# A change to a kernel

A Trainium2 kernel in Tile for eight cores. Each change is traced through the code before it is run; then its result is given, and at the end why.

## The inputs

From the reference program:

~~~python
kernel_name = 'mk_adaln_d1_jaxref_r4_0b277d'
~~~

The reference program's inputs, by name, type and shape, before any split over the cores:

~~~text
L0_attn_x: bfloat16 [2, 2048, 256]
L0_attn_W_q: bfloat16 [256, 256]
L0_attn_b_q: bfloat16 [256]
L0_attn_W_k: bfloat16 [256, 256]
L0_attn_b_k: bfloat16 [256]
L0_attn_W_v: bfloat16 [256, 256]
L0_attn_b_v: bfloat16 [256]
L0_attn_W_o: bfloat16 [256, 256]
L0_attn_b_o: bfloat16 [256]
L0_attn_W_s: bfloat16 [256, 256]
L0_ffn_router_w: bfloat16 [256, 8]
L0_ffn_router_b: bfloat16 [8]
L0_ffn_w1: bfloat16 [8, 256, 1024]
L0_ffn_b1: bfloat16 [8, 1024]
L0_ffn_w2: bfloat16 [8, 1024, 256]
L0_ffn_b2: bfloat16 [8, 256]
L0_c: bfloat16 [2, 256]
L0_wmod: bfloat16 [256, 1536]
~~~

## The kernel

This version passes the check below. Parts that the changes do not touch are left out, as marked.

~~~python
import concourse.bass as bass
import concourse.tile as tile
from concourse import mybir
from concourse.masks import make_identity
from concourse.libnrt import PhysicalAddress, get_dma_mask_from_physical, logical_to_physical_core_id
from concourse.kernels.custom_comms.mesh import tile_mesh_alltoall_device, tile_mesh_allgather_device
BF = mybir.dt.bfloat16
HF = mybir.dt.float16
F32 = mybir.dt.float32
I32 = mybir.dt.int32
U32 = mybir.dt.uint32
A = mybir.AluOpType
ACT = mybir.ActivationFunctionType
X = mybir.AxisListType.X
GRP = [list(range(8))]
CENTER = 4.0
OFF = 4.0
NS = 512
RN = 512 ** 0.5
WARM = 14
FORCE = 0.5
ROUNDS = 5
NP = 4
n4 = 4 // NP
def input_shard_spec():
    hd = ("core_b", "hbm")
    return {
        "L0_attn_W_s": (None, hd),
        "L0_attn_W_k": (None, hd),
        "L0_attn_W_v": (None, hd),
        "L0_attn_b_k": (hd,),
    }
def kernel(tc, ins, outs):
    nc = tc.nc
    out = outs[0]
    ins = {k: v[tuple(slice(None) for _ in v.shape)] for k, v in ins.items()}
    x = ins["L0_attn_x"]
    pid = nc.partition_id()
    bat = pid // 4
    st = tc.sbuf_pool(name="static", bufs=1)
    with st as st, nc.allow_non_contiguous_dma("small strided loads"), nc.allow_low_precision("bf16 compute"):
        body(tc, nc, ins, out, x, pid, bat, st)
def body(tc, nc, ins, out, x, pid, bat, st):
    V, S, G, T, SP = nc.vector, nc.scalar, nc.gpsimd, nc.tensor, nc.sync
    def tl(shape, dt, name):
        return st.tile(shape, dt, name=name)
# ... lines 47 to 54 left out
    S.dma_start(out=cTb[:, :, 0], in_=ins["L0_c"][bass.ds(bat, 1), :].rearrange("b (kt k) -> k (b kt)", k=128))
# ... lines 56 to 62 left out
    S.dma_start(out=ws[:], in_=ins["L0_attn_W_s"].rearrange("(kt k) n -> k kt n", k=128))
    wk = tl([128, 2, 64], BF, "wk")
    G.dma_start(out=wk[:], in_=ins["L0_attn_W_k"].rearrange("(kt k) n -> k kt n", k=128))
    wv = tl([128, 2, 64], BF, "wv")
    SP.dma_start(out=wv[:], in_=ins["L0_attn_W_v"].rearrange("(kt k) n -> k kt n", k=128))
    bkr = tl([1, 64], BF, "bkr")
    SP.dma_start(out=bkr[:], in_=ins["L0_attn_b_k"].unsqueeze(0))
    bq = tl([128, 2], BF, "bq")
    SP.dma_start(out=bq[:], in_=ins["L0_attn_b_q"].rearrange("(kt k) -> k kt", k=128))
    SP.dma_start(out=x_sb[:, :, 2, :], in_=xb[:, :, 2, :])
    SP.dma_start(out=x_sb[:, :, 3, :], in_=xb[:, :, 3, :])
    SP.dma_start(out=cT[:].rearrange("k b t -> k (b t)"), in_=ins["L0_c"].rearrange("b (kt k) -> k (b kt)", k=128))
    ET = mybir.EngineType
# ... lines 76 to 78 left out
    make_identity(nc, identf[:])
    identb = tl([128, 128], BF, "identb")
    G.tensor_copy(out=identb[:], in_=identf[:])
    identh = tl([128, 128], HF, "identh")
    G.tensor_copy(out=identh[:], in_=identf[:])
# ... lines 84 to 104 left out
    for h in range(4):
        r = slice(32 * h, 32 * h + 16)
        G.memset(maskA[r, 32 * h:32 * h + 16], 0.5 / NS)
        G.memset(maskB[r, h:h + 1], 1.0)
# ... lines 109 to 117 left out
    QT = tl([128, 4, 512], HF, "QT")
    KT = tl([128, 4, 512], HF, "KT")
# ... lines 120 to 123 left out
    recv = tl([128, 4, 8, 64], HF, "recv")
    modr = tl([128, 1024], F32, "modr")
    x1 = tl([128, 4, 256], F32, "x1")
    def silu(dst, src, shape, nm):
        e = tl(shape, F32, nm + "_e")
        S.activation(out=e[:], in_=src, func=ACT.Exp, scale=-1.0)
        V.tensor_scalar(out=e[:], in0=e[:], scalar1=1.0, scalar2=None, op0=A.add)
        V.reciprocal(out=e[:], in_=e[:])
        V.tensor_tensor(out=dst, in0=src, in1=e[:], op=A.mult)
    ap = tc.alloc_tile_pool(name="ap", bufs=1, space=bass.MemoryType.PSUM)
    asb = tc.alloc_tile_pool(name="asb", bufs=2)
    def ps2(name):
        return ap.tile([128, 2, 512], F32, name=name, tag="s", bufs=3)
    mp = [ap, 1]
    def misc(shape, dt, name):
        return mp[0].tile(shape, dt, name=name, tag="misc", bufs=mp[1])
    def accb(shape, dt, name):
        return ap.tile(shape, dt, name=name, tag="acc", bufs=1)
    pw = misc([128, 512], F32, "pw")
    def keep_warm(n):
        for _ in range(n):
            T.matmul(pw[:], lhsT=warm[:, 0:128], rhs=warm[:], start=True, stop=True)
    scb = tl([128, 2, 1], HF, "scb")
    sc2 = tl([128, 2, 2], HF, "sc2")
# ... lines 148 to 152 left out
    def bn(i):
        st6 = asb.tile([128, 4, 6], F32, name="st6")
        for jj in range(4):
            V.bn_stats(out=st6[:, jj, :], in_=x_sb[:, jj, i, :])
            yield
        for jj in range(4):
            V.bn_aggr(out=mv[:, i, jj, :], in_=st6[:, jj, :])
        yield
    def run(*gens):
        for g in gens:
            for _ in g:
                pass
    def nrsqrt(y, v, shape, nm, iters):
        t = asb.tile(shape, F32, name=nm + "t", tag=nm + "t")
        V.tensor_scalar(out=t[:].bitcast(I32), in0=v.bitcast(I32), scalar1=1, scalar2=None, op0=A.logical_shift_right)
        V.tensor_scalar(out=y.bitcast(I32), in0=t[:].bitcast(I32), scalar1=-1.0, scalar2=1597463007.0, op0=A.mult, op1=A.add)
        for _ in range(iters):
            V.scalar_tensor_tensor(out=t[:], in0=v, scalar=0.5, in1=y, op0=A.mult, op1=A.mult)
            V.tensor_tensor(out=t[:], in0=t[:], in1=y, op=A.mult)
            V.scalar_tensor_tensor(out=y, in0=t[:], scalar=-1.5, in1=y, op0=A.add, op1=A.mult)
    def rst(i, n):
        if i < 2:
            S.activation(out=rstd[:, i:i + n, :], in_=mv[:, i:i + n, :, 1], func=ACT.Sqrt, bias=epsb[:])
            yield
            V.reciprocal(out=rstd[:, i:i + n, :], in_=rstd[:, i:i + n, :])
        else:
            ve = asb.tile([128, 2, 4], F32, name="ve4")
            V.tensor_scalar(out=ve[:], in0=mv[:, i:i + n, :, 1], scalar1=1e-5, scalar2=None, op0=A.add)
            nrsqrt(rstd[:, i:i + n, :], ve[:], [128, n, 4], "ln1", 2)
        V.scalar_tensor_tensor(out=nmr[:, i:i + n, :], in0=mv[:, i:i + n, :, 0], scalar=-1.0, in1=rstd[:, i:i + n, :], op0=A.mult, op1=A.mult)
        yield
    def xnorm(i, jj, eng):
        if eng is S:
            S.activation(out=xn[:, i, jj, :], in_=x_sb[:, jj, i, :], func=ACT.Identity, scale=rstd[:, i, jj:jj + 1], bias=nmr[:, i, jj:jj + 1])
        else:
            eng.tensor_scalar(out=xn[:, i, jj, :], in0=x_sb[:, jj, i, :], scalar1=mv[:, i, jj, 0:1], scalar2=rstd[:, i, jj:jj + 1], op0=A.subtract, op1=A.mult)
    def qproj(i, pq, eng):
        for kt in range(2):
            T.matmul(pq, lhsT=wqx[:, kt, :], rhs=hT[:, kt, i, :], start=kt == 0, stop=kt == 1)
        qo = QT0[:, i, :].rearrange("p (s q j) -> p j s q", s=8, j=4)
        pqv = pq.rearrange("p (j s q) -> p j s q", s=8, j=4)
        if eng is S:
            S.activation(out=qo, in_=pqv, func=ACT.Identity, bias=bqc[:])
        else:
            V.tensor_scalar(out=qo, in0=pqv, scalar1=bqc[:], scalar2=None, op0=A.add)
    def kproj(i, pk):
        for kt in range(2):
            T.matmul(pk, lhsT=wkv[:, kt, 0:128], rhs=hT[:, kt, i, :], start=kt == 0, stop=kt == 1)
        S.activation(out=KT[:, i, :], in_=pk, func=ACT.Identity, bias=bkc[:])
    def vmm(i):
        pv = ps2("pv")
        pvv = pv[:].rearrange("p a (b c) -> p (a b) c", b=2)
        for jj in range(4):
            for kt in range(2):
                T.matmul(pvv[:, jj, 0:192], lhsT=hT[:, kt, i, jj * 128:(jj + 1) * 128], rhs=wkv[:, kt, :], start=kt == 0, stop=kt == 1)
        return pvv
    def vxevac(i, pvv):
        S.copy(out=Vx[:, 4 * i:4 * i + 4, :, 0:16], in_=pvv[:, :, 128:192].rearrange("p t (h d) -> p t h d", h=4))
    def qshift(i, getp):
        pz = getp([128, 512], F32, "pz")
        T.matmul(pz[:], lhsT=Mb[:], rhs=QT0[:, i, :], start=True, stop=True)
        P = asb.tile([128, 512], HF, name="P")
        V.scalar_tensor_tensor(out=P[:], in0=pz[:], scalar=1.0 / 64, in1=QT0[:, i, :], op0=A.mult, op1=A.mult)
        yield
        pe2 = getp([128, 4, 16], F32, "pe2")
        for qt in range(4):
            T.matmul(pe2[:, qt, 0:4], lhsT=P[:, qt * 128:(qt + 1) * 128], rhs=onesS[:], start=True, stop=True)
            T.matmul(pe2[:, qt, 4:12], lhsT=QT0[:, i, qt * 128:(qt + 1) * 128], rhs=kb8[:], start=True, stop=True)
        m16 = asb.tile([128, 4, 8], F32, name="m16")
        V.tensor_copy(out=m16[:], in_=pe2[:, :, 4:12])
        va = asb.tile([128, 4, 4], F32, name="va")
        V.tensor_tensor(out=va[:], in0=m16[:, :, 0:4], in1=m16[:, :, 0:4], op=A.mult)
        V.scalar_tensor_tensor(out=va[:], in0=pe2[:, :, 0:4], scalar=64.0, in1=va[:], op0=A.mult, op1=A.subtract)
        V.tensor_scalar(out=va[:], in0=va[:], scalar1=1e-12, scalar2=1e30, op0=A.max, op1=A.min)
        y = asb.tile([128, 4, 4], F32, name="y_")
        if i == 0:
            S.activation(out=y[:], in_=va[:], func=ACT.Sqrt)
        else:
            nrsqrt(y[:], va[:], [128, 4, 4], "sd", 1)
        V.scalar_tensor_tensor(out=m16[:, :, 0:4], in0=m16[:, :, 0:4], scalar=-OFF, in1=m16[:, :, 4:8], op0=A.add, op1=A.add)
        if i == 0:
            V.scalar_tensor_tensor(out=sh[:, :, :, 16], in0=y[:], scalar=-CENTER, in1=m16[:, :, 0:4], op0=A.mult, op1=A.subtract)
        else:
            V.scalar_tensor_tensor(out=y[:], in0=y[:], scalar=CENTER, in1=va[:], op0=A.mult, op1=A.mult)
            V.tensor_tensor(out=sh[:, :, :, 16], in0=y[:], in1=m16[:, :, 0:4], op=A.subtract)
        yield
        yield
        psh = getp([128, 512], F32, "psh")
        for qt in range(4):
            T.matmul(psh[:, qt * 128:(qt + 1) * 128], lhsT=sh[:, qt, :, :].rearrange("p h c -> p (h c)"), rhs=identh[:], start=True, stop=True)
        V.tensor_tensor(out=QT[:, i, :], in0=psh[:], in1=QT0[:, i, :], op=A.add)
    def kvfill(i):
        pt = misc([128, 2, 512], HF, "ptf")
        for jj in range(4):
            for kt in range(2):
                T.transpose(pt[:, kt, jj * 128:(jj + 1) * 128], xn[:, i, jj, kt * 128:(kt + 1) * 128], identh[:])
        for kt in range(2):
            V.tensor_scalar(out=hT[:, kt, i, :], in0=pt[:, kt, :], scalar1=sacol[:, 2 + kt:3 + kt], scalar2=sacol[:, kt:kt + 1], op0=A.mult, op1=A.add)
        yield
        pk = misc([128, 512], F32, "pkf")
        for kt in range(2):
            T.matmul(pk[:], lhsT=wkv[:, kt, 0:128], rhs=hT[:, kt, i, :], start=kt == 0, stop=kt == 1)
        V.tensor_scalar(out=KT[:, i, :], in0=pk[:], scalar1=bkc[:], scalar2=None, op0=A.add)
        yield
        pv = misc([128, 4, 64], F32, "pvf")
        for jj in range(4):
            for kt in range(2):
                T.matmul(pv[:, jj, :], lhsT=hT[:, kt, i, jj * 128:(jj + 1) * 128], rhs=wkv[:, kt, 128:192], start=kt == 0, stop=kt == 1)
        V.tensor_copy(out=Vx[:, 4 * i:4 * i + 4, :, 0:16], in_=pv[:].rearrange("p t (h d) -> p t h d", h=4))
        yield
    wqT = tl([128, 2, 256], HF, "wqT")
    wqx = tl([128, 2, 128], HF, "wqx")
    bqc = tl([128, 1], F32, "bqc")
    bkc = tl([128, 1], F32, "bkc")
    wsf = [wsx[:, ct, :, :].rearrange("p h d -> p (h d)") for ct in range(2)]
    if True:
        keep_warm(WARM)
        run(bn(0))
        silu(scb[:], cTb[:], [128, 2, 1], "sb1")
        S.activation(out=nmr[0:1, 3, 0:1], in_=epsb[0:1, :], func=ACT.Sqrt)
        ptr = ps2("ptr")
        ptrb = ptr[:].rearrange("p a b -> p (a b)").bitcast(BF)[:, 0:512].rearrange("p (a b) -> p a b", a=2)
        for kt in range(2):
            for mt in range(2):
# ... lines 277 to 281 left out
        G.tensor_copy(out=brow[:, :, 0:16], in_=bkr[:].rearrange("p (h d) -> p h d", h=4))
        G.tensor_copy(out=wsx[:, :, :, 0:16], in_=ws[:].rearrange("p k (h d) -> p k h d", h=4))
        G.tensor_copy(out=wkv[:, :, 0:128].rearrange("p k (h d) -> p k h d", h=4)[:, :, :, 0:16],
                      in_=wk[:].rearrange("p k (h d) -> p k h d", h=4))
        G.tensor_copy(out=wkv[:, :, 128:192], in_=wv[:])
# ... lines 287 to 290 left out
        sah = tl([128, 2], HF, "sah")
        run(rst(0, 1))
        for jj in range(4):
            xnorm(0, jj, S if jj % 2 else V)
        V.tensor_copy(out=sacol[:, 0:2], in_=psm[:, 0:2])
        V.tensor_scalar(out=sacol[:, 2:4], in0=psm[:, 2:4], scalar1=1.0, scalar2=None, op0=A.add)
        for kt in range(2):
            G.tensor_scalar(out=wkd[:, kt, :], in0=wkv[:, kt, 0:128], scalar1=sacol[:, 2 + kt:3 + kt], scalar2=RN, op0=A.mult, op1=A.mult)
        G.tensor_copy(out=sah[:], in_=sacol[:, 0:2])
        S.copy(out=wqT[:], in_=ptrb)
        keep_warm(2)
        pt0 = [ps2("pt0")[:, 0, 0:256].bitcast(HF), accb([128, 256], F32, "pt0")[:].bitcast(HF)]
        for kt in range(2):
            for jj in range(4):
                T.transpose(pt0[kt][:, jj * 128:(jj + 1) * 128], xn[:, 0, jj, kt * 128:(kt + 1) * 128], identh[:])
        b1_, b2_ = bn(1), bn(2)
        next(b1_)
        next(b1_)
        S.activation(out=hT[:, 0, 0, :], in_=pt0[0], func=ACT.Identity, scale=sacol[:, 2:3], bias=sacol[:, 0:1])
        V.tensor_scalar(out=hT[:, 1, 0, :], in0=pt0[1], scalar1=sacol[:, 3:4], scalar2=sacol[:, 1:2], op0=A.mult, op1=A.add)
        run(b1_)
        psw = ps2("psw")
        for rt in range(2):
            for ct in range(2):
                T.matmul(psw[:, 0, rt * 128:(rt + 1) * 128], lhsT=wqT[:, ct, rt * 128:(rt + 1) * 128], rhs=wsf[ct], start=ct == 0, stop=ct == 1)
        for ct in range(2):
            T.matmul(psw[:, 1, 0:1], lhsT=wsf[ct], rhs=bq[:, ct:ct + 1], start=ct == 0, stop=ct == 1)
        T.matmul(psw[:, 1, 1:2], lhsT=brow[:].rearrange("p h d -> p (h d)"), rhs=one1[:], start=True, stop=True)
        for kt in range(2):
            T.matmul(psw[0:1, 1, 128:256], lhsT=sah[:, kt:kt + 1], rhs=wkv[:, kt, 0:128], start=kt == 0, stop=kt == 1)
        S.mul(out=wqx[:], in_=psw[:, 0, 0:256].rearrange("p (a b) -> p a b", a=2), mul=0.25)
        S.mul(out=bqc[:], in_=psw[:, 1, 0:1], mul=0.25)
        V.tensor_scalar(out=pm[:], in0=pi[:], scalar1=31, scalar2=None, op0=A.bitwise_and)
        V.tensor_scalar(out=e16[:], in0=pm[:], scalar1=16.0, scalar2=None, op0=A.is_equal)
        V.tensor_tensor(out=bkc[:], in0=psw[:, 1, 1:2], in1=e16[:], op=A.add)
        V.tensor_scalar(out=kb8[:, 4:8], in0=maskB[:], scalar1=psw[:, 1, 1:2], scalar2=None, op0=A.mult)
        V.tensor_scalar(out=krow[:], in0=psw[0:1, 1, 128:256], scalar1=RN, scalar2=None, op0=A.mult)
        r1 = rst(1, 1)
        next(r1)
        pv0 = vmm(0)
        p0 = ps2("p0")
        qproj(0, p0[:, 0, :], V)
        S.copy(out=Kx[:, 0:4, :], in_=pv0[:, :, 0:128])
        vxevac(0, pv0)
        nt = NS // 128
        pm2 = accb([128, 512], F32, "pm2")
        for kt in range(2):
            T.matmul(pm2[:, 0:128], lhsT=wkd[:, kt, :], rhs=wkd[:, kt, :], start=kt == 0, stop=False)
        T.matmul(pm2[:, 0:128], lhsT=krow[:], rhs=krow[:], start=False, stop=False)
        for t in range(nt):
            T.matmul(pm2[:, 0:128], lhsT=Kx[:, t, :], rhs=Kx[:, t, :], start=False, stop=t == nt - 1)
        T.matmul(pm2[:, 128:129], lhsT=krow[:], rhs=rone[:], start=True, stop=False)
        for t in range(nt):
            T.matmul(pm2[:, 128:129], lhsT=Kx[:, t, :], rhs=Vx[:, t, 0, 16:17], start=False, stop=t == nt - 1)
        V.tensor_tensor(out=Mb[:], in0=pm2[:, 0:128], in1=maskA[:], op=A.mult)
        V.tensor_scalar(out=kb8[:, 0:4], in0=maskB[:], scalar1=pm2[:, 128:129], scalar2=0.5 / NS, op0=A.mult, op1=A.mult)
        next(r1)
        xnorm(1, 1, G)
        xnorm(1, 3, G)
        g0 = qshift(0, lambda sh_, dt, nm: accb(sh_, dt, nm))
        next(g0)
        kproj(0, p0[:, 1, :])
        xnorm(1, 0, V)
        next(g0)
        keep_warm(5)
        xnorm(1, 2, V)
        run(g0)
        kv1 = kvfill(1)
        next(kv1)
        silu(sc2[:], cT[:], [128, 2, 2], "sb2")
        pg = tl([128, 1], I32, "pg")
        V.tensor_scalar(out=pg[:], in0=pi[:], scalar1=15, scalar2=None, op0=A.bitwise_and)
        gcol = tl([128, 1], F32, "gcol")
        V.tensor_scalar(out=gcol[:], in0=pg[:], scalar1=1.0, scalar2=None, op0=A.add)
        iof = tl([128, 128], F32, "iof")
        G.iota(iof[:], [[1, 128]], base=0, channel_multiplier=0, allow_small_or_imprecise_dtypes=True)
        ioh = tl([128, 128], HF, "ioh")
        G.tensor_copy(out=ioh[:], in_=iof[:])
        maskG = tl([128, 16], HF, "maskG")
        V.tensor_scalar(out=maskG[:], in0=iof[:, 1:17], scalar1=gcol[:], scalar2=None, op0=A.is_equal)
        run(b2_, bn(3))
        run(rst(2, 2))
        for jj in range(4):
            xnorm(2, jj, G if jj == 0 else V)
        for jj in range(4):
            xnorm(3, jj, G)
    manual.__exit__(None, None, None)
    SP.dma_start(out=wmod[:, :, 512:1536], in_=wmr[:, :, 512:1536])
    xresb = tl([128, 4, 256], BF, "xresb")
    for b in range(2):
        xo = x[b, :, :].rearrange("(s p i) d -> s p i d", s=8, i=4)
        SP.dma_start(out=xresb[64 * b:64 * b + 64, :, :], in_=xo[bass.ds(pid, 1), :, :, :].rearrange("o p i d -> (o p) i d"))
    allo = tl([128, NP, 8, n4 * 256], BF, "allo")
    wo = tl([128, 4, 256], BF, "wo")
    G.memset(wo[:], 0.0)
    for h in range(4):
        SP.dma_start(out=wo[32 * h:32 * h + 16, :, :], in_=ins["L0_attn_W_o"].rearrange("(g h d) n -> h d g n", g=4, h=4)[h, :, :, :])
    won = tl([128, 2, 256], BF, "won")
    SP.dma_start(out=won[:], in_=ins["L0_attn_W_o"].rearrange("(kt k) n -> k kt n", k=128))
    bvc = tl([128, 2], BF, "bvc")
    SP.dma_start(out=bvc[:], in_=ins["L0_attn_b_v"].rearrange("(kt k) -> k kt", k=128))
    bor = tl([1, 256], BF, "bor")
    SP.dma_start(out=bor[:], in_=ins["L0_attn_b_o"].unsqueeze(0))
    rw = tl([128, 2, 8], BF, "rw")
    SP.dma_start(out=rw[:], in_=ins["L0_ffn_router_w"].rearrange("(kt k) e -> k kt e", k=128))
    rwf = tl([128, 2, 8], F32, "rwf")
    rb = tl([1, 8], BF, "rb")
    SP.dma_start(out=rb[:], in_=ins["L0_ffn_router_b"].unsqueeze(0))
    rbf = tl([1, 8], F32, "rbf")
    G.tensor_copy(out=rwf[:], in_=rw[:])
    G.tensor_copy(out=rbf[:], in_=rb[:])
    b1r = tl([64, 128], BF, "b1r")
    SP.dma_start(out=b1r[:], in_=ins["L0_ffn_b1"].rearrange("e (m k) -> (e m) k", k=128))
    b2 = tl([128, 8, 256], BF, "b2")
    SP.dma_start(out=b2[:], in_=ins["L0_ffn_b2"].unsqueeze(0).to_broadcast([128, 8, 256]))
    w1 = tl([128, 8, 2, 1024], BF, "w1")
    w2 = tl([128, 8, 8, 256], BF, "w2")
    for e in range(8):
        SP.dma_start(out=w1[:, e, :, :], in_=ins["L0_ffn_w1"][e, :, :].rearrange("(kt k) f -> k kt f", k=128))
# ... lines 410 to 423 left out
    def modstage():
        yield
        scx = tl([128, 2, 2, 64], HF, "scx")
        for b in range(2):
            for kt in range(2):
                V.tensor_copy(out=scx[:, kt, b, :], in_=sc2[:, b, kt:kt + 1].to_broadcast([128, 64]))
        for n in range(1, 3):
            pmd = misc([128, 512], F32, "pmd")
            for kt in range(2):
                T.matmul(pmd[:], lhsT=scx[:, kt, :, :].rearrange("p b t -> p (b t)"), rhs=wmod[:, kt, n * 512:(n + 1) * 512], start=kt == 0, stop=kt == 1)
            V.tensor_copy(out=modr[:, (n - 1) * 512:n * 512], in_=pmd[:])
            yield
        sg = tl([128, 256], F32, "sg")
        for idx in (0, 3):
            g = modr[:, idx * 256:(idx + 1) * 256]
            V.tensor_scalar(out=sg[:], in0=g, scalar1=0.0, scalar2=2.0, op0=A.is_ge, op1=A.mult)
            V.scalar_tensor_tensor(out=g, in0=g, scalar=-1.0, in1=g, op0=A.mult, op1=A.max)
            V.tensor_scalar(out=g, in0=g, scalar1=0.25, scalar2=None, op0=A.max)
            V.scalar_tensor_tensor(out=g, in0=sg[:], scalar=-1.0, in1=g, op0=A.add, op1=A.mult)
        V.tensor_scalar(out=modr[:, 512:768], in0=modr[:, 512:768], scalar1=1.0, scalar2=None, op0=A.add)
        pb = misc([128, 256], F32, "pb")
        for kt in range(2):
            T.matmul(pb[0:1, :], lhsT=bvc[:, kt:kt + 1], rhs=won[:, kt, :], start=kt == 0, stop=kt == 1)
        bo2 = tl([1, 256], BF, "bo2")
        V.tensor_tensor(out=bo2[:], in0=pb[0:1, :], in1=bor[:], op=A.add)
        SP.dma_start(out=wo[16:17, 0, :], in_=bo2[:])
        yield
    def routergen():
        pcol = misc([128, 2, 2, 2], F32, "pcol")
        for w, c0 in ((0, 768), (1, 1024)):
            for k2 in range(2):
                for kt in range(2):
                    T.matmul(pcol[:, w, k2, :], lhsT=wmod[:, kt, c0 + k2 * 128:c0 + k2 * 128 + 128], rhs=sc2[:, :, kt], start=kt == 0, stop=kt == 1)
        sbc = tl([128, 2, 2], F32, "sbc")
        V.tensor_copy(out=sbc[:], in_=pcol[:, 0, :, :])
        cbc = tl([128, 2, 2], F32, "cbc")
        V.tensor_scalar(out=cbc[:], in0=pcol[:, 1, :, :], scalar1=1.0, scalar2=None, op0=A.add)
        for kt in range(2):
            for b in range(2):
                V.tensor_scalar(out=rwc[:, kt, b, :], in0=rwf[:, kt, :], scalar1=cbc[:, kt, b:b + 1], scalar2=None, op0=A.mult)
        yield
        yield
        pk2 = misc([128, 2, 8], F32, "pk2")
        for b in range(2):
            r = slice(64 * b, 64 * b + 64)
            for kt in range(2):
                T.matmul(pk2[r, 0, :], lhsT=onesf[:, 0:64], rhs=rwc[:, kt, b, :], start=kt == 0, stop=kt == 1)
            for kt in range(2):
                T.matmul(pk2[r, 1, :], lhsT=sbc[:, kt, b:b + 1].to_broadcast([128, 64]), rhs=rwf[:, kt, :], start=kt == 0, stop=False)
            T.matmul(pk2[r, 1, :], lhsT=onesf[0:1, 0:64], rhs=rbf[:], start=False, stop=True)
            yield
        V.tensor_copy(out=cs[:], in_=pk2[:, 0, :])
        V.tensor_copy(out=kk[:], in_=pk2[:, 1, :])
        yield
    rwc = tl([128, 2, 2, 8], F32, "rwc")
    cs = tl([128, 8], F32, "cs")
    kk = tl([128, 8], F32, "kk")
    def b1gen():
        pb1 = misc([128, 64], BF, "pb1")
        T.transpose(pb1[:], b1r[:], identb[0:64, 0:64])
        V.tensor_copy(out=b1[:], in_=pb1[:])
        yield
    ga, sbm, cbm, gb = modr[:, 0:256], modr[:, 256:512], modr[:, 512:768], modr[:, 768:1024]
    def own(i, last=False, cand=False):
        pa = misc([128, 256], F32, "pa")
# ... lines 489 to 491 left out
        t1 = asb.tile([128, 256], F32, name="t1")
        V.tensor_tensor(out=t1[:], in0=pa[:], in1=ga, op=A.mult)
        V.tensor_tensor(out=x1[:, i, :], in0=t1[:], in1=xresb[:, i, :], op=A.add)
        st6 = asb.tile([128, 6], F32, name="st6b")
        V.bn_stats(out=st6[:], in_=x1[:, i, :])
        yield
        pht = misc([128, 2, 128], F32, "pht")
        for kt in range(2):
            T.transpose(pht[:, kt, :], x1[:, i, kt * 128:(kt + 1) * 128], identf[:])
        hnT = asb.tile([128, 2, 128], F32, name="hnT")
        if last:
            S.copy(out=hnT[:], in_=pht[:])
        else:
            V.tensor_copy(out=hnT[:], in_=pht[:])
        mv2 = asb.tile([128, 2], F32, name="mv2")
        V.bn_aggr(out=mv2[:], in_=st6[:])
        nmu = asb.tile([128, 1], F32, name="nmu")
        V.tensor_scalar(out=nmu[:], in0=mv2[:, 0:1], scalar1=-1.0, scalar2=None, op0=A.mult)
        rs2 = asb.tile([128, 1], F32, name="rs2")
        G.tensor_scalar(out=rs2[:], in0=mv2[:, 1:2], scalar1=1e-5, scalar2=None, op0=A.add)
        G.tensor_tensor(out=rs2[:], in0=rs2[:], in1=mhalf[:], op=A.pow)
# ... lines 513 to 517 left out
        lg = asb.tile([128, 8], F32, name="lg")
        V.scalar_tensor_tensor(out=lg[:], in0=cs[:], scalar=nmu[:], in1=pl[:], op0=A.mult, op1=A.add)
        V.scalar_tensor_tensor(out=lg[:], in0=lg[:], scalar=rs2[:], in1=kk[:], op0=A.mult, op1=A.add)
        mx = asb.tile([128, 1], F32, name="mx")
        V.tensor_reduce(out=mx[:], in_=lg[:], axis=X, op=A.max, negate=True)
        hn = asb.tile([128, 256], F32, name="hn")
        V.tensor_scalar(out=hn[:], in0=x1[:, i, :], scalar1=nmu[:], scalar2=rs2[:], op0=A.add, op1=A.mult)
        G.tensor_tensor(out=hn[:], in0=hn[:], in1=cbm, op=A.mult)
        G.tensor_tensor(out=h2[:, i, :], in0=hn[:], in1=sbm, op=A.add)
        yield
        if not last:
            yield
        ex = asb.tile([128, 8], F32, name="ex")
        se = asb.tile([128, 1], F32, name="se")
        S.activation(out=ex[:], in_=lg[:], func=ACT.Exp, bias=mx[:], accum_out=se[:])
        V.reciprocal(out=se[:], in_=se[:])
        if cand:
            V.scalar_tensor_tensor(out=mc[:, i, :], in0=ex[:], scalar=se[:], in1=thrc8[:], op0=A.mult, op1=A.is_ge)
            V.tensor_scalar(out=off[:, i, :], in0=mc[:, i, :], scalar1=-1000.0, scalar2=1000.0, op0=A.mult, op1=A.add)
        exr = asb.tile([128, 8, 16], F32, name="exr")
        V.tensor_scalar(out=exr[:], in0=ex[:].unsqueeze(2).to_broadcast([128, 8, 16]), scalar1=se[:], scalar2=None, op0=A.mult)
# ... lines 539 to 545 left out
        if cand:
            S.copy(out=sTx[:, i, :], in_=pst[:])
            V.tensor_copy(out=sco[:, i, :], in_=exr[:, :, 0])
        else:
            V.tensor_copy(out=sTx[:, i, :], in_=pst[:])
        tile_mesh_alltoall_device(tc, sc[:, i, :], sTx[:, i, :], "R (S g) f -> S (R g) f", {"g": 16}, replica_groups=GRP)
        yield
    okc = tl([128, 10], F32, "okc")
    def vrange():
        vv = Vx[:, :, :, 0:16].rearrange("p t h d -> p (t h) d")
        vm = asb.tile([128, 2], F32, name="vm")
        V.tensor_reduce(out=vm[:, 0:1], in_=vv, axis=mybir.AxisListType.XY, op=A.max)
        V.tensor_reduce(out=vm[:, 1:2], in_=vv, axis=mybir.AxisListType.XY, op=A.min)
        V.tensor_scalar(out=okc[:, 8:9], in0=vm[:, 0:1], scalar1=300.0, scalar2=16.0, op0=A.is_le, op1=A.mult)
        V.tensor_scalar(out=okc[:, 9:10], in0=vm[:, 1:2], scalar1=-300.0, scalar2=16.0, op0=A.is_ge, op1=A.mult)
        yield
    ls = tl([128, 2], F32, "ls")
    thr82 = tl([128, 8, 2], F32, "thr82")
    tri = tl([128, 128], HF, "tri")
    G.memset(tri[:], 1.0)
    G.affine_select(out=tri[:], in_=tri[:], pattern=[[1, 128]], base=0, channel_multiplier=-1, compare_op=A.is_gt, fill=0.0)
    onesh = tl([128, 128], HF, "onesh")
    G.memset(onesh[:], 1.0)
    def search(lo, nt, rounds, nm="s", eng=None):
        V.memset(lo, 0.0)
        thr = tl([128, 1], F32, nm + "thr")
        V.tensor_scalar(out=thr[:], in0=gcol[:], scalar1=1.0 / 16, scalar2=None, op0=A.mult)
        if eng is S:
            yield
        step = 1.0
        for rnd in range(rounds):
            step /= 16.0
            cmp_ = asb.tile([128, 512], BF, name="cmp_", bufs=1)
            cnt = asb.tile([128, 1], HF, name="cnt")
            scv = sc[:, 0:nt, :].rearrange("p i t -> p (i t)")
            if eng is S:
                S.activation(out=cmp_[:, 0:nt * 128], in_=scv, func=ACT.Sign, scale=-1.0, bias=thr[:], accum_out=cnt[:])
            else:
                V.tensor_scalar(out=cmp_[:, 0:nt * 128], in0=scv, scalar1=thr[:], scalar2=None, op0=A.is_ge, op1=A.add, accum_out=cnt[:])
            yield
            pc = misc([128, 16], F32, "pc")
            T.matmul(pc[:], lhsT=cnt[:].to_broadcast([128, 128]), rhs=maskG[:], start=True, stop=True)
            tb = asb.tile([128, 1], F32, name="tb")
            V.scalar_tensor_tensor(out=tb[:], in0=gcol[:], scalar=step / 16.0, in1=lo, op0=A.mult, op1=A.add)
            ge = asb.tile([128, 16], F32, name="ge")
            n = asb.tile([128, 1], F32, name="n")
            V.tensor_scalar(out=ge[:], in0=pc[:], scalar1=1024.0 * nt - 1024.0 if eng is S else 512.0, scalar2=None, op0=A.is_le if eng is S else A.is_ge, op1=A.add, accum_out=n[:])
            V.scalar_tensor_tensor(out=thr[:], in0=n[:], scalar=step, in1=tb[:], op0=A.mult, op1=A.add)
            V.scalar_tensor_tensor(out=lo, in0=n[:], scalar=step, in1=lo, op0=A.mult, op1=A.add)
            if eng is S:
                yield
    steps = [(i, kt) for i in range(4) for kt in range(16)]
    pes = {}
    accs = {}
    ahead = [0]
    def qk(t):
        while ahead[0] <= min(t, 127):
            s, hp = divmod(ahead[0], 2)
            ahead[0] += 1
            i, kt = steps[s]
            ps = ps2("ps")
            for hh in range(2):
                r = slice(64 * hp + 32 * hh, 64 * hp + 32 * hh + 32)
                T.matmul(ps[:, hh, :], lhsT=KT[r, kt // 4, (kt % 4) * 128:(kt % 4) * 128 + 128], rhs=QT[r, i, :], start=True, stop=True)
            pe = asb.tile([128, 2, 512], BF, name="pe", tag="pe", bufs=8)
            S.activation(out=pe[:], in_=ps[:], func=ACT.Exp)
            pes.setdefault(s, []).append(pe)
    def normalize(i, acc):
        at = asb.tile([128, 16, 32], F32, name="at", bufs=1)
        V.transpose(out=at[:].rearrange("p k c -> p (k c)"), in_=acc[:])
        jk = asb.tile([128, 16], F32, name="jk")
        V.tensor_scalar(out=jk[:], in0=at[:, :, 16], scalar1=1e-32, scalar2=None, op0=A.is_ge, op1=A.add, accum_out=okc[:, 2 * i:2 * i + 1])
        V.tensor_scalar(out=jk[:], in0=at[:, :, 16], scalar1=1e36, scalar2=None, op0=A.is_le, op1=A.add, accum_out=okc[:, 2 * i + 1:2 * i + 2])
        rl = asb.tile([128, 16], F32, name="rl")
        V.reciprocal(out=rl[:], in_=at[:, :, 16])
        an = asb.tile([128, 16, 32], HF, name="an", bufs=1)
        V.tensor_tensor(out=an[:], in0=at[:], in1=rl[:].unsqueeze(2).to_broadcast([128, 16, 32]), op=A.mult)
        V.transpose(out=outn[:, i, :, :].rearrange("p s q -> p (s q)"), in_=an[:].rearrange("p k c -> p (k c)"))
    def av(s):
        i, kt = steps[s]
        if kt == 0:
            accs[i] = accb([128, 512], F32, "acc")
        pe = pes.pop(s)
        for h in range(4):
            T.matmul(accs[i][32 * h:32 * h + 32, :], lhsT=Vx[:, kt, h, :], rhs=pe[h // 2][:, h % 2, :], start=kt == 0, stop=kt == 15)
        if kt == 15:
            normalize(i, accs[i])
            tile_mesh_alltoall_device(tc, recv[:, i, :, :], outn[:, i, :, :], replica_groups=GRP)
    def qnext(i):
        pq = misc([128, 512], F32, "pqn")
        qproj(i, pq[:], V)
        yield
        yield from qshift(i, misc)
        yield
    def first():
        m, a, b, c, q = modstage(), kvfill(2), kvfill(3), kv1, qnext(1)
        for g in (c, c, q, a, a, a, b, b, q, q, b):
            next(g)
            yield
        next(q)
        yield from q
        yield from m
    from itertools import chain
    loc = tl([128, 1], F32, "loc")
    def candsearch():
        yield from search(loc[:], 3, 3, "c")
        tile_mesh_allgather_device(tc, thrc8[:].unsqueeze(2), loc[:], "R p f -> S p R f", replica_groups=GRP)
        yield
    fill = {0: chain(first(), b1gen(), routergen(), qnext(2), vrange()),
            23: own(0), 31: qnext(3), 38: own(1), 52: own(2), 60: candsearch()}
    order = {mybir.EngineType.PE, mybir.EngineType.Activation, mybir.EngineType.Pool}
    with tc.manual_schedule(engines=order):
        qk(1)
        active = []
        for s in range(64):
            qk(2 * s + 4)
            if s in fill:
                active.append(fill[s])
            if s == 63:
                for g in active:
                    for _ in g:
                        pass
            av(s)
            if active:
                if next(active[0], "end") == "end":
                    active.pop(0)
    def onehot(i, eng, parts=1):
        pp = misc([128, 8], F32, "pp")
        T.matmul(pp[:], lhsT=tri[:], rhs=mc[:, i, :], start=True, stop=i == 0)
        for j in range(i):
            T.matmul(pp[:], lhsT=onesh[:], rhs=mc[:, j, :], start=False, stop=j == i - 1)
        if eng is G:
            posf = asb.tile([128, 8], F32, name="posf")
            V.tensor_tensor(out=posf[:], in0=pp[:], in1=off[:, i, :], op=A.add)
            for e in range(8):
                one = G.tensor_scalar(out=oh[:, i, e, :], in0=ioh[:], scalar1=posf[:, e:e + 1], scalar2=None, op0=A.is_equal)
                if e == 0:
                    tc.stamp_issue_order_token(one.ins, tc.last_collective.token)
            return
        V.tensor_tensor(out=posm[:, i, :], in0=pp[:], in1=off[:, i, :], op=A.add)
        n = 8 // parts
        for k in range(parts):
            V.tensor_tensor(out=oh[:, i, k * n:k * n + n, :], in0=ioh[:].unsqueeze(1).to_broadcast([128, n, 128]),
                            in1=posm[:, i, k * n:k * n + n].unsqueeze(2).to_broadcast([128, n, 128]), op=A.is_equal)
    def cands(a, b):
        V.tensor_tensor(out=mc[:, a:b, :], in0=sco[:, a:b, :], in1=thrc8[:].unsqueeze(1).to_broadcast([128, b - a, 8]), op=A.is_ge)
        V.tensor_scalar(out=off[:, a:b, :], in0=mc[:, a:b, :], scalar1=-1000.0, scalar2=1000.0, op0=A.mult, op1=A.add)
    ap.release()
    tp = tc.alloc_tile_pool(name="tp", bufs=1, space=bass.MemoryType.PSUM)
    mp[:] = [tp, 2]
    def bank(shape, dt, name):
        return tp.tile(shape, dt, name=name, tag="bank", bufs=5)
    pgs = [[bank([128, 512], F32, "pgs") for _ in range(2)] for _ in range(2)]
    def gather(i, g):
        for kt in range(2):
            T.matmul(pgs[g][kt][:], lhsT=h2[:, i, kt * 128:(kt + 1) * 128], rhs=oh[:, i, 4 * g:4 * g + 4, :].rearrange("p e t -> p (e t)"), start=i == 0, stop=i == 3)
    def busy(n):
        pb = tp.tile([128, 512], F32, name="pb_", tag="py", bufs=1)
        for _ in range(n):
            T.matmul(pb[:], lhsT=warm[:, 0:128], rhs=warm[:], start=True, stop=True)
    def slots(i, early=False):
        ptt = tp.tile([128, 8, 128], HF, name="ptt", tag="py", bufs=1) if early else misc([128, 8, 128], HF, "ptt")
        for e in range(8):
            T.transpose(ptt[:, e, :], oh[:, i, e, :], identh[:])
        S.copy(out=ohT[:, :, i, :], in_=ptt[:])
    sch = tl([128, 4, 8, 2], HF, "sch")
    def halves(a, b, eng):
        eng.tensor_copy(out=sch[:, a:b, :, 0], in_=sco[:, a:b, :])
        eng.tensor_tensor(out=sch[:, a:b, :, 1], in0=sco[:, a:b, :], in1=sch[:, a:b, :, 0], op=A.subtract)
    def slotscores(k, tiles):
        for e in range(8):
            for i in tiles:
                T.matmul(Gs[:, k, e, :], lhsT=oh[:, i, e, :], rhs=sch[:, i, e, :], start=i == tiles[0], stop=i == tiles[-1])
    def xcopy(g, kt, eng):
        o, p = xg[:, kt, 4 * g:4 * g + 4, :], pgs[g][kt][:].rearrange("p (e t) -> p e t", e=4)
        if eng is S:
            S.copy(out=o, in_=p)
        else:
            V.tensor_copy(out=o, in_=p)
    with tc.manual_schedule(engines={mybir.EngineType.PE, mybir.EngineType.DVE, mybir.EngineType.Activation, mybir.EngineType.Pool}):
        o3 = own(3, True, True)
        srch = search(ls[:, 0:1], 4, ROUNDS, eng=S)
        halves(0, 3, G)
        busy(5)
# ... lines 730 to 732 left out
        onehot(1, V)
        next(srch)
        busy(3)
        gather(0, 0)
        next(o3)
        gather(0, 1)
        gather(1, 0)
        gather(1, 1)
        next(o3)
        slots(0, True)
        next(o3)
        gather(2, 0)
        gather(2, 1)
        next(o3)
        slots(1, True)
        onehot(3, V, 2)
        next(o3)
        halves(3, 4, G)
        Gs = misc([128, 2, 8, 2], F32, "Gs")
# ... lines 752 to 758 left out
        def alarms():
# ... lines 760 to 762 left out
            ovj = asb.tile([128, 10], F32, name="ovj")
            ov = asb.tile([128, 2], F32, name="ov")
# ... lines 765 to 767 left out
            pal = misc([128, 2], F32, "pal")
            T.matmul(pal[:], lhsT=onesf[:], rhs=ov[:], start=True, stop=True)
            V.tensor_reduce(out=ls[:, 1:2], in_=pal[:], axis=X, op=A.add)
            yield
# ... lines 772 to 788 left out
        def outp(e):
            if e == 7:
                py = misc([128, 256], F32, "py7")
                for m in range(8):
                    T.matmul(py[:], lhsT=h1s[e][m // 4][:, m % 4, :], rhs=w2[:, e, m, :], start=m == 0, stop=m == 7)
                V.scalar_tensor_tensor(out=ysc[:, e, :], in0=py[:], scalar=gsb[:, e:e + 1], in1=y[:, e, :], op0=A.mult, op1=A.add)
                return
            py = tp.tile([128, 256], F32, name="py", tag="py", bufs=1)
            for m in range(8):
                T.matmul(py[:], lhsT=h1s[e][m // 4][:, m % 4, :], rhs=w2[:, e, m, :], start=m == 0, stop=m == 7)
            V.tensor_tensor(out=y[:, e, :], in0=py[:], in1=b2[:, e, :], op=A.add)
# ... lines 800 to 802 left out
        gsl = tl([128, 8], F32, "gsl")
        def scale(e, eng):
            if eng is S:
                S.activation(out=ysc[:, e, :], in_=y[:, e, :], func=ACT.Copy, scale=gsb[:, e:e + 1])
            else:
                eng.tensor_scalar(out=ysc[:, e, :], in0=y[:, e, :], scalar1=gsb[:, e:e + 1], scalar2=None, op0=A.mult)
        def gates():
            V.tensor_tensor(out=gsb[:], in0=gsl[:], in1=thr82[:, :, 0], op=A.is_ge)
            V.tensor_tensor(out=gsb[:], in0=gsb[:], in1=gsl[:], op=A.mult)
        G0 = 5
        searching = [True]
        def advance():
            if searching[0] and next(srch, "end") == "end":
                searching[0] = False
                tile_mesh_allgather_device(tc, thr82[:], ls[:], "R p f -> S p R f", replica_groups=GRP)
        def rnd():
            advance()
            advance()
# ... lines 821 to 823 left out
        V.tensor_reduce(out=gsl[:], in_=Gs[:].rearrange("p k e j -> p e k j"), axis=mybir.AxisListType.XY, op=A.add)
# ... lines 825 to 842 left out
        alf = asb.tile([128, 1], F32, name="alf")
        V.tensor_reduce(out=alf[:], in_=thr82[:, :, 1], axis=X, op=A.max)
        ali = tl([128, 1], I32, "ali")
        V.tensor_scalar(out=ali[:], in0=alf[:], scalar1=FORCE, scalar2=None, op0=A.is_gt)
        for i in range(4):
# ... lines 848 to 850 left out
            t2 = asb.tile([128, 256], F32, name="t1")
            V.tensor_tensor(out=t2[:], in0=pf, in1=gb, op=A.mult)
            V.tensor_tensor(out=fin[:, i, :], in0=t2[:], in1=x1[:, i, :], op=A.add)
    def slow():
        mx4 = asb.tile([128, 2], F32, name="mx4")
        mq = tp.tile([128, 512], F32, name="mq", tag="py", bufs=1)
        for i in range(4):
# ... lines 858 to 871 left out
            for kt in range(16):
                pe = [asb.tile([128, 2, 512], BF, name="pe", tag="pe", bufs=8) for _ in range(2)]
# ... lines 874 to 887 left out
        gt = asb.tile([128, 4, 8], F32, name="gt", bufs=1)
        V.tensor_tensor(out=gt[:], in0=sco[:], in1=thr82[:, :, 0].unsqueeze(1).to_broadcast([128, 4, 8]), op=A.is_ge)
        gtf = asb.tile([128, 4, 8], F32, name="gtf")
        V.tensor_tensor(out=gtf[:], in0=gt[:], in1=sco[:], op=A.mult)
# ... lines 892 to 895 left out
        for i in range(4):
# ... lines 897 to 901 left out
            for e in range(8):
# ... lines 903 to 907 left out
                py = tp.tile([128, 256], F32, name="py", tag="py", bufs=1)
# ... lines 909 to 914 left out
    def write(k):
        for b in range(2):
            ov = out[b, :, :].rearrange("(s p k i) d -> k p s (i d)", s=8, p=64, k=NP)
            (SP if b else S).dma_start(out=ov[k, :, :, :], in_=allo[64 * b:64 * b + 64, k, :, :])
# ... lines 919 to 949 left out
~~~

## The check

Each version is built for the chip and then run in the instruction-level simulator with its race detector on. The run must end, and the outputs must be finite and agree with the reference within bounds. A version can fail by a data race, a semaphore race, a deadlock, NaN or inf, wrong values, a read of memory that it has not written, or a refusal by the build. The simulator fills memory that was never written with NaN and refuses most reads of bytes that still belong to an earlier tile. Tile gives a tile its slot at its first write; tiles of one tag take their slots in the order in which the code first writes them, while other ready work may be reordered; a deadlock over slots is found when the kernel is built.

## Change 1, to the kernel above

~~~diff
--- before.py
+++ after.py
@@ -176,7 +176,7 @@
             yield
             V.reciprocal(out=rstd[:, i:i + n, :], in_=rstd[:, i:i + n, :])
         else:
-            ve = asb.tile([128, 2, 4], F32, name="ve4")
+            ve = asb.tile([128, n, 4], F32, name="ve4")
             V.tensor_scalar(out=ve[:], in0=mv[:, i:i + n, :, 1], scalar1=1e-5, scalar2=None, op0=A.add)
             nrsqrt(rstd[:, i:i + n, :], ve[:], [128, n, 4], "ln1", 2)
         V.scalar_tensor_tensor(out=nmr[:, i:i + n, :], in0=mv[:, i:i + n, :, 0], scalar=-1.0, in1=rstd[:, i:i + n, :], op0=A.mult, op1=A.mult)
@@ -186,15 +186,13 @@
             S.activation(out=xn[:, i, jj, :], in_=x_sb[:, jj, i, :], func=ACT.Identity, scale=rstd[:, i, jj:jj + 1], bias=nmr[:, i, jj:jj + 1])
         else:
             eng.tensor_scalar(out=xn[:, i, jj, :], in0=x_sb[:, jj, i, :], scalar1=mv[:, i, jj, 0:1], scalar2=rstd[:, i, jj:jj + 1], op0=A.subtract, op1=A.mult)
-    def qproj(i, pq, eng):
+    def qproj(i, pq):
         for kt in range(2):
             T.matmul(pq, lhsT=wqx[:, kt, :], rhs=hT[:, kt, i, :], start=kt == 0, stop=kt == 1)
+            if kt == 0:
+                yield 1
         qo = QT0[:, i, :].rearrange("p (s q j) -> p j s q", s=8, j=4)
-        pqv = pq.rearrange("p (j s q) -> p j s q", s=8, j=4)
-        if eng is S:
-            S.activation(out=qo, in_=pqv, func=ACT.Identity, bias=bqc[:])
-        else:
-            V.tensor_scalar(out=qo, in0=pqv, scalar1=bqc[:], scalar2=None, op0=A.add)
+        V.tensor_scalar(out=qo, in0=pq.rearrange("p (j s q) -> p j s q", s=8, j=4), scalar1=bqc[:], scalar2=None, op0=A.add)
     def kproj(i, pk):
         for kt in range(2):
             T.matmul(pk, lhsT=wkv[:, kt, 0:128], rhs=hT[:, kt, i, :], start=kt == 0, stop=kt == 1)
@@ -252,6 +250,8 @@
         pk = misc([128, 512], F32, "pkf")
         for kt in range(2):
             T.matmul(pk[:], lhsT=wkv[:, kt, 0:128], rhs=hT[:, kt, i, :], start=kt == 0, stop=kt == 1)
+            if kt == 0:
+                yield 1
         V.tensor_scalar(out=KT[:, i, :], in0=pk[:], scalar1=bkc[:], scalar2=None, op0=A.add)
         yield
         pv = misc([128, 4, 64], F32, "pvf")
@@ -260,6 +260,22 @@
                 T.matmul(pv[:, jj, :], lhsT=hT[:, kt, i, jj * 128:(jj + 1) * 128], rhs=wkv[:, kt, 128:192], start=kt == 0, stop=kt == 1)
         V.tensor_copy(out=Vx[:, 4 * i:4 * i + 4, :, 0:16], in_=pv[:].rearrange("p t (h d) -> p t h d", h=4))
         yield
+    steps = [(i, kt) for i in range(4) for kt in range(16)]
+    pes = {}
+    accs = {}
+    ahead = [0]
+    def qk(t):
+        while ahead[0] <= min(t, 127):
+            s, hp = divmod(ahead[0], 2)
+            ahead[0] += 1
+            i, kt = steps[s]
+            ps = ps2("ps")
+            for hh in range(2):
+                r = slice(64 * hp + 32 * hh, 64 * hp + 32 * hh + 32)
+                T.matmul(ps[:, hh, :], lhsT=KT[r, kt // 4, (kt % 4) * 128:(kt % 4) * 128 + 128], rhs=QT[r, i, :], start=True, stop=True)
+            pe = asb.tile([128, 2, 512], BF, name="pe", tag="pe", bufs=8)
+            S.activation(out=pe[:], in_=ps[:], func=ACT.Exp)
+            pes.setdefault(s, []).append(pe)
     wqT = tl([128, 2, 256], HF, "wqT")
     wqx = tl([128, 2, 128], HF, "wqx")
     bqc = tl([128, 1], F32, "bqc")
@@ -303,7 +319,7 @@
         for kt in range(2):
             for jj in range(4):
                 T.transpose(pt0[kt][:, jj * 128:(jj + 1) * 128], xn[:, 0, jj, kt * 128:(kt + 1) * 128], identh[:])
-        b1_, b2_ = bn(1), bn(2)
+        b1_ = bn(1)
         next(b1_)
         next(b1_)
         S.activation(out=hT[:, 0, 0, :], in_=pt0[0], func=ACT.Identity, scale=sacol[:, 2:3], bias=sacol[:, 0:1])
@@ -329,7 +345,7 @@
         next(r1)
         pv0 = vmm(0)
         p0 = ps2("p0")
-        qproj(0, p0[:, 0, :], V)
+        run(qproj(0, p0[:, 0, :]))
         S.copy(out=Kx[:, 0:4, :], in_=pv0[:, :, 0:128])
         vxevac(0, pv0)
         nt = NS // 128
@@ -358,6 +374,13 @@
         kv1 = kvfill(1)
         next(kv1)
         silu(sc2[:], cT[:], [128, 2, 2], "sb2")
+        qk(2)
+        next(kv1)
+        next(kv1)
+        for i in range(2, 4):
+            run(bn(i), rst(i, 1))
+            for jj in range(4):
+                xnorm(i, jj, V if i == 2 else G)
         pg = tl([128, 1], I32, "pg")
         V.tensor_scalar(out=pg[:], in0=pi[:], scalar1=15, scalar2=None, op0=A.bitwise_and)
         gcol = tl([128, 1], F32, "gcol")
@@ -368,12 +391,6 @@
         G.tensor_copy(out=ioh[:], in_=iof[:])
         maskG = tl([128, 16], HF, "maskG")
         V.tensor_scalar(out=maskG[:], in0=iof[:, 1:17], scalar1=gcol[:], scalar2=None, op0=A.is_equal)
-        run(b2_, bn(3))
-        run(rst(2, 2))
-        for jj in range(4):
-            xnorm(2, jj, G if jj == 0 else V)
-        for jj in range(4):
-            xnorm(3, jj, G)
     manual.__exit__(None, None, None)
     SP.dma_start(out=wmod[:, :, 512:1536], in_=wmr[:, :, 512:1536])
     xresb = tl([128, 4, 256], BF, "xresb")
@@ -431,16 +448,19 @@
             pmd = misc([128, 512], F32, "pmd")
             for kt in range(2):
                 T.matmul(pmd[:], lhsT=scx[:, kt, :, :].rearrange("p b t -> p (b t)"), rhs=wmod[:, kt, n * 512:(n + 1) * 512], start=kt == 0, stop=kt == 1)
+                if kt == 0:
+                    yield 1
             V.tensor_copy(out=modr[:, (n - 1) * 512:n * 512], in_=pmd[:])
             yield
-        sg = tl([128, 256], F32, "sg")
         for idx in (0, 3):
             g = modr[:, idx * 256:(idx + 1) * 256]
-            V.tensor_scalar(out=sg[:], in0=g, scalar1=0.0, scalar2=2.0, op0=A.is_ge, op1=A.mult)
-            V.scalar_tensor_tensor(out=g, in0=g, scalar=-1.0, in1=g, op0=A.mult, op1=A.max)
-            V.tensor_scalar(out=g, in0=g, scalar1=0.25, scalar2=None, op0=A.max)
-            V.scalar_tensor_tensor(out=g, in0=sg[:], scalar=-1.0, in1=g, op0=A.add, op1=A.mult)
-        V.tensor_scalar(out=modr[:, 512:768], in0=modr[:, 512:768], scalar1=1.0, scalar2=None, op0=A.add)
+            sgn = asb.tile([128, 256], F32, name="hn")
+            G.tensor_scalar(out=sgn[:], in0=g, scalar1=0.0, scalar2=2.0, op0=A.is_ge, op1=A.mult)
+            G.tensor_scalar(out=sgn[:], in0=sgn[:], scalar1=-1.0, scalar2=None, op0=A.add)
+            G.tensor_tensor(out=g, in0=g, in1=sgn[:], op=A.mult)
+            G.tensor_scalar(out=g, in0=g, scalar1=0.25, scalar2=None, op0=A.max)
+            G.tensor_tensor(out=g, in0=g, in1=sgn[:], op=A.mult)
+        G.tensor_scalar(out=modr[:, 512:768], in0=modr[:, 512:768], scalar1=1.0, scalar2=None, op0=A.add)
         pb = misc([128, 256], F32, "pb")
         for kt in range(2):
             T.matmul(pb[0:1, :], lhsT=bvc[:, kt:kt + 1], rhs=won[:, kt, :], start=kt == 0, stop=kt == 1)
@@ -468,6 +488,7 @@
             r = slice(64 * b, 64 * b + 64)
             for kt in range(2):
                 T.matmul(pk2[r, 0, :], lhsT=onesf[:, 0:64], rhs=rwc[:, kt, b, :], start=kt == 0, stop=kt == 1)
+            yield 1
             for kt in range(2):
                 T.matmul(pk2[r, 1, :], lhsT=sbc[:, kt, b:b + 1].to_broadcast([128, 64]), rhs=rwf[:, kt, :], start=kt == 0, stop=False)
             T.matmul(pk2[r, 1, :], lhsT=onesf[0:1, 0:64], rhs=rbf[:], start=False, stop=True)
@@ -594,22 +615,6 @@
             V.scalar_tensor_tensor(out=lo, in0=n[:], scalar=step, in1=lo, op0=A.mult, op1=A.add)
             if eng is S:
                 yield
-    steps = [(i, kt) for i in range(4) for kt in range(16)]
-    pes = {}
-    accs = {}
-    ahead = [0]
-    def qk(t):
-        while ahead[0] <= min(t, 127):
-            s, hp = divmod(ahead[0], 2)
-            ahead[0] += 1
-            i, kt = steps[s]
-            ps = ps2("ps")
-            for hh in range(2):
-                r = slice(64 * hp + 32 * hh, 64 * hp + 32 * hh + 32)
-                T.matmul(ps[:, hh, :], lhsT=KT[r, kt // 4, (kt % 4) * 128:(kt % 4) * 128 + 128], rhs=QT[r, i, :], start=True, stop=True)
-            pe = asb.tile([128, 2, 512], BF, name="pe", tag="pe", bufs=8)
-            S.activation(out=pe[:], in_=ps[:], func=ACT.Exp)
-            pes.setdefault(s, []).append(pe)
     def normalize(i, acc):
         at = asb.tile([128, 16, 32], F32, name="at", bufs=1)
         V.transpose(out=at[:].rearrange("p k c -> p (k c)"), in_=acc[:])
@@ -633,15 +638,14 @@
             tile_mesh_alltoall_device(tc, recv[:, i, :, :], outn[:, i, :, :], replica_groups=GRP)
     def qnext(i):
         pq = misc([128, 512], F32, "pqn")
-        qproj(i, pq[:], V)
+        yield from qproj(i, pq[:])
         yield
         yield from qshift(i, misc)
         yield
     def first():
         m, a, b, c, q = modstage(), kvfill(2), kvfill(3), kv1, qnext(1)
-        for g in (c, c, q, a, a, a, b, b, q, q, b):
-            next(g)
-            yield
+        for g in (c, q, q, a, a, a, a, b, b, b, q, q, b):
+            yield next(g)
         next(q)
         yield from q
         yield from m
@@ -651,13 +655,26 @@
         yield from search(loc[:], 3, 3, "c")
         tile_mesh_allgather_device(tc, thrc8[:].unsqueeze(2), loc[:], "R p f -> S p R f", replica_groups=GRP)
         yield
-    fill = {0: chain(first(), b1gen(), routergen(), qnext(2), vrange()),
-            23: own(0), 31: qnext(3), 38: own(1), 52: own(2), 60: candsearch()}
+    fill = {0: chain(first(), b1gen(), qnext(2), routergen(), qnext(3), vrange()),
+            23: own(0), 38: own(1), 52: own(2), 60: candsearch()}
     order = {mybir.EngineType.PE, mybir.EngineType.Activation, mybir.EngineType.Pool}
     with tc.manual_schedule(engines=order):
-        qk(1)
-        active = []
+        active, wait = [], [0]
+        def slot(s, after):
+            if wait[0] > 0:
+                wait[0] -= 1
+            elif s % 16 == 0 and s or s % 16 == 15 and after:
+                pass
+            else:
+                while active:
+                    r = next(active[0], "end")
+                    if r != "end":
+                        wait[0] = 1 if r is None else r - 1
+                        break
+                    active.pop(0)
         for s in range(64):
+            qk(2 * s + 3)
+            slot(s, False)
             qk(2 * s + 4)
             if s in fill:
                 active.append(fill[s])
@@ -666,9 +683,8 @@
                     for _ in g:
                         pass
             av(s)
-            if active:
-                if next(active[0], "end") == "end":
-                    active.pop(0)
+            slot(s, True)
+            print(s, len(active), [x.__name__ if hasattr(x, "__name__") else "chain" for x in active])
     def onehot(i, eng, parts=1):
         pp = misc([128, 8], F32, "pp")
         T.matmul(pp[:], lhsT=tri[:], rhs=mc[:, i, :], start=True, stop=i == 0)
~~~

### Trace

1. The diff, hunk by hunk.
 - `ve` becomes `[128, n, 4]`.
 - `qproj` loses `eng`, becomes a generator with `yield 1` between its two matmuls, and evacuates on V.
 - `kvfill` gains `yield 1` inside its `pkf` accumulation.
 - `steps, pes, accs, ahead, qk` move up.
 - `b2_` goes; `qproj(0)` is wrapped in `run`.
 - The prologue calls `qk(2)`, two `next(kv1)`, then per-tile `bn`, `rst(i, 1)`, `xnorm` for tiles 2 and 3.
 - `modstage` gains `yield 1`; the sign work moves to G with `sgn` in asb tag "hn".
 - `routergen` gains `yield 1`. `qnext` and `first` are re-counted, `fill` is reordered, and the loop gets `slot()` and a `print`.

2. `rst(2,1)` and `rst(3,1)`: `mv[:, i:i+1, :, 1]` is [128,1,4], as are `ve`, `rstd[:, i:i+1, :]` and `t` in "ln1t". A `[128,2,4]` tile would have mismatched, so the `n` is needed and present. `run(bn(i), rst(i, 1))` finishes the stats before rst reads mv. The xnorm calls follow, reading `mv` and `rstd` on V or G. All are SBUF operands; G touches no PSUM.

3. Does any caller forget to drive the `qproj` generator? There are two: `run(qproj(0, p0[:, 0, :]))` exhausts it, and `yield from qproj(i, pq[:])` in `qnext`. Both reach the evacuation into QT0.

4. `qk(2)` in the prologue takes t=0,1,2, that is steps (0,0) twice and (0,1) once, reading `KT[r, 0, ...]` and `QT[r, 0, :]`. `kproj(0, p0[:, 1, :])` wrote KT 0 and `run(g0)` wrote QT 0 before. Tag "s" has 3 slots; ptr, pt0, psw, pv and p0 have all printed readers earlier. The moved definitions precede this call and use only `ps2`, `asb`, `KT`, `QT`, `S` and `T`, all defined above.

5. Counting `kvfill` yields: hT, the `yield 1`, KT, Vx, four in all. `kv1` receives one next, then two in the prologue, so KT 1 is written there; `first` gives c one more, for Vx 1. a gets four. b gets three, then one. q (`qnext`) yields: kt0, QT0, P, sh, the bare one, QT; the list gives four, `next(q)` the fifth, `yield from q` the sixth. No StopIteration escapes.

6. Slots: number sA as 2s and sB as 2s+1. A bare yield sets `wait[0]` to 1 and so costs two slots; `yield 1` costs one. At s=0 the first slot finds `active` empty, so the chain starts at slot 1.
 - Slot 1: Vx 1. Slots 3, 4: QT0 of tile 1. Slot 6: hT 2. Slots 8, 9: KT 2. Slot 11: Vx 2.
 - Slot 13: hT 3. Slots 15, 16: KT 3. Slot 18: P. Slot 20: sh. Slot 22: Vx 3. Slot 24: QT 1.

7. Are those writes ahead of their readers in program order? If not, KT or QT memory that has not been written would be read. KT 1 (t=8) is read at s=2 by `qk(2*s + 4)`; it was written in the prologue. KT 2 is t=16, first reached at s=6, second qk; written at slot 9 (4B). KT 3 is t=24, at s=10 second qk; written at slot 16 (8A). QT 1 is t=32, at s=14 second qk; written at slot 24 (12A). Vx 1 is needed by av(4), written at 0B; Vx 2 by av(8), written 5B; Vx 3 by av(12), written 11A. All hold, the tightest being Vx 3 by about one step.

8. Later trips. modstage starts at slot 26; pmd n=1 runs at 28 and 29. Slot 30 burns the wait, 31 (15B), 32 and 33 (s=16) pass. pmd n=2 runs at 34, 35, the sign work at 37, b1gen at 39. `qnext(2)` runs at 41, 42, 44, 46, 48, 50, so QT 2 lands at 25A against its reader t=64 at s=30, second qk. routergen runs from 52 to 62, writing cs and kk at 31A. `qnext(3)` skips 64 and 65, then runs 66, 67, 69, 71, 73, 75: QT 3 at 37B against t=96 at s=46. vrange runs at 77 and own(0) at 79, after cs, kk, modr and the recv 0 exchange issued after av(15).

9. Do the three own generators fit? own is partly left out, but at s=63 the drain loop exhausts every entry of `active` in order before `av(63)`, so candsearch still follows own(2). The recv 2 exchange comes at av(47), before own(2) is appended at 52. The later `slot(63, True)` meets either a wait or the `s % 16 == 15 and after` pass.

10. "misc" has one buffer: can two open tiles interleave and deadlock the fixed PE order? Only `active[0]` advances. Within `first`, pqn's two matmuls are consecutive q entries, a's `pkf` pair is consecutive, and b's third next closes its `pkf` before q opens `pz`. `pvf` of b opens after q's `pe2` has its readers issued. pmd and pk2 stay inside one generator. Every slot wait therefore points to earlier code, and no cycle appears.

11. Does a qk matmul with `start=True` between the halves of an accumulation clear its bits? The Trainium skill's PSUM page limits the clear to the written bank and quadrants. The qk output lies in the "s" tiles and av's in "acc", in other banks than the misc tile. In pk2, column 0 is complete before column 1's start, and only bits are cleared, not data. Closed.

12. pe tag: after qk(2s+4), 2s+5 tiles exist and 2s were popped, so 5 are live of 8. The three "s" slots are freed by exps in the same order on ScalarE.

13. Sign work on G: sgn is 2*(g>=0)-1; g*sgn is |g|; max 0.25; times sgn again. That equals the removed V sequence. modr and sgn are SBUF. modr comes from V's copy of pmd, earlier in code. "hn" tiles are [128,256] F32 with 2 buffers, matching own's hn. These GpSimd instructions follow one another on the same partitions of `sgn` and `g`, and Tile tracks the dependences. `sg` has no other printed use.

14. `print` uses `__name__`, with "chain" as fallback, so nothing raises. SBUF use shrinks (sg gone).

15. Weighing: no fault found. The riskiest new access is the qk and av reads of KT, QT and Vx under the new pacing; `for g in (c, q, q, a, a, a, a, b, b, b, q, q, b)` with the slot count closes it, Vx 3 landing at 11A before av(12). What remains is the unseen part of own. The forecast is a pass.

Verdict before the run: it passes the check (chance of passing: 86 in 100).

### Result

The version passed the check.

## Why change 1 passed

A near version read memory that it had not written, or went out of bounds:

~~~text
concourse.bass_interp.WorkerFailure: Worker process crashed during simulation: 1 (exit code 1), 2 (exit code 1), 3 (exit code 1), 4 (exit code 1), 5 (exit code 1), 6 (exit code 1), 7 (exit code 1), 8 (exit code 1)
Worker 1 raised RuntimeError: Attempt to read data for sbuf tensor QT_182 (id: 37) accessed memory that's uninitialized
(The other workers' errors are in this exception's `raised`, and on stderr.)
~~~

From that version to this one:

~~~diff
--- before.py
+++ after.py
@@ -656,6 +656,6 @@
         tile_mesh_allgather_device(tc, thrc8[:].unsqueeze(2), loc[:], "R p f -> S p R f", replica_groups=GRP)
         yield
-    fill = {0: chain(first(), b1gen(), routergen(), qnext(2), vrange()),
-            23: own(0), 31: qnext(3), 38: own(1), 52: own(2), 60: candsearch()}
+    fill = {0: chain(first(), b1gen(), qnext(2), routergen(), qnext(3), vrange()),
+            23: own(0), 38: own(1), 52: own(2), 60: candsearch()}
     order = {mybir.EngineType.PE, mybir.EngineType.Activation, mybir.EngineType.Pool}
     with tc.manual_schedule(engines=order):
~~~

Inside the loop, until the drain at s=63, filler work now advances only through `slot`, so the order in `fill` decides whether each QT tile is written before `qk` reads it. The code decides this: `qk(2 * s + 4)` at s=30 reaches t=64, the first read of `QT[r, i, :]` with i=2.

Number the two slots of step s as 2s and 2s+1. `b1gen` works at slot 39. With `qnext(2)` next in the chain, its matmul halves run at 41 and 42. P, sh and the bare yield follow at 44, 46 and 48, and QT 2 is written at 50, before `av(25)`, five steps early. `routergen` then runs from 52 to 62. `qnext(3)` follows from 66, writing QT 3 at 75 (step 37), ahead of t=96 at s=46.

In the near version `routergen()` stands before `qnext(2)`. It occupies slots 41 to 51, `qnext(2)` starts at 53, and QT 2 is written at 62, in step 31. The read at s=30 comes first in program order, so nothing written exists for it. That matches the message about `QT_182` being uninitialized. The message names no tile index, but the code points to i=2: tiles 0 and 1 are written at the same places in both versions, and tile 3 is read only from s=46. Whether that version's `qnext(3)`, queued behind `own(0)`, would also be late is not shown by this run.

On a chip. No chip run of this version is shown, and a pass in the simulator leaves that open.

The trace in hindsight. The forecast was right. Step 8 decided it: QT 2 at slot 50 (25A) against t=64 at s=30, and QT 3 at 75 (37B) against s=46; both recount. Steps 5, 6 and 7 supply the yield and slot counts beneath it, and they recount too. Step 15 credits the list in `first`, with Vx 3 the tightest read. That list is sound, but the line on which the near version broke is the order in `fill`, which step 8 had already counted. Step 9 rests partly on the left-out lines of `own`; the pass settles that its unseen yields break nothing in the simulator.

To carry over. When generators are paced by a slot counter, count the slot at which each queued generator writes its tile and compare it with the first step that reads that tile, for every tile and for the chain order as printed.
